# A change to a kernel

A Trainium2 kernel in raw Bass. Each change is traced through the code before it is run; then its result is given, and at the end why.

## The inputs

From the reference program:

~~~python
kernel_name = 'mk_xattn_ffn_d1_seqx_r8_60aa10'
~~~

The reference program's inputs, by name, type and shape:

~~~text
x: float32 [32, 64, 256]
ctx_2048: float32 [32, 64, 256]
mask_BxS2_ik0: int32 [32, 64]
L0_xattn_Wq: float32 [256, 256]
L0_xattn_bq: float32 [256]
L0_xattn_Wk: float32 [256, 256]
L0_xattn_bk: float32 [256]
L0_xattn_Wv: float32 [256, 256]
L0_xattn_bv: float32 [256]
L0_xattn_Wo: float32 [256, 256]
L0_xattn_bo: float32 [256]
L0_xattn_ln_gamma: float32 [256]
L0_xattn_ln_beta: float32 [256]
L0_xattn_residual_scale: float32 []
L0_ffn_gate_w: float32 [8, 256]
L0_ffn_wd: float32 [8, 64, 256]
L0_ffn_bd: float32 [8, 64]
L0_ffn_wu: float32 [8, 256, 64]
L0_ffn_bu: float32 [8, 256]
L0_ffn_ws_d: float32 [64, 256]
L0_ffn_bs_d: float32 [64]
L0_ffn_ws_u: float32 [256, 64]
L0_ffn_bs_u: float32 [256]
~~~

## The kernel

This version passes the check below. Parts that the changes do not touch are left out, as marked.

~~~python
import numpy as np
import concourse.bass as bass
from concourse import mybir
from contextlib import ExitStack
B, S, H = 32, 64, 256
NH, HD = 16, 16
NE, BOT = 8, 64
TOK = B * S
P = 128
KT = H // P
CH = 256
NCH = TOK // CH
TPC = CH // P
BPC = CH // S
PAIRS = NH // 2
PPH = PAIRS // KT
PM = NE * BOT // P
SG = BOT + NE
LN_EPS = 1e-5
SUM_EPS = 1e-8
SCORE_SCALE = 1.0 / float(np.sqrt(HD))
# ... lines 22 to 29 stand in the diff
    ACT = mybir.ActivationFunctionType
    es = ExitStack()
    with es:
        def sb(name, shape, dt=f32):
            return es.enter_context(nc.sbuf_tensor(name, shape, dt))
        def sem(name):
# ... lines 36 to 42 stand in the diff
        wsg_sb = sb("wsg_sb", [P, KT, SG])
# ... lines 44 to 49 stand in the diff
        iota = sb("iota", [P, NE])
        mask_i = sb("mask_i", [P, B], mybir.dt.int32)
        mask_f = sb("mask_f", [P, B])
        e_cap = sb("e_cap", [P, B])
        rs_in, rs, rs2 = sb("rs_in", [P, 1]), sb("rs", [P, 1]), sb("rs2", [P, 1])
        x_sb = sb("x_sb", [P, NCH * TPC * H])
        y_sb = sb("y_sb", [P, NCH * TPC * H])
        ctx_sb = sb("ctx_sb", [P, KT, CH])
        st1, mv1 = sb("st1", [P, TPC, 6]), sb("mv1", [P, TPC, 2])
        ve1, rstd1 = sb("ve1", [P, TPC]), sb("rstd1", [P, TPC])
        nm1, nmr1 = sb("nm1", [P, TPC]), sb("nmr1", [P, TPC])
# ... lines 61 to 78 stand in the diff
        g_sb, gc_sb = sb("g_sb", [P, PM, CH]), sb("gc_sb", [P, PM, CH])
        hs_sb = sb("hs_sb", [P, CH])
        lg_sb = sb("lg_sb", [SG, CH])
        lt_sb, m8 = sb("lt_sb", [P, TPC, NE]), sb("m8", [P, TPC, NE])
        i8 = sb("i8", [P, TPC, NE], mybir.dt.uint32)
        eq0, eq1 = sb("eq0", [P, TPC, NE]), sb("eq1", [P, TPC, NE])
# ... lines 85 to 88 left out
        banks = [es.enter_context(nc.psum_tensor(f"bank{n}", [P, 512], f32)) for n in range(8)]
        b_t, b_q, b_k, b_s, b_pv, b_den, b_o = (banks[0], banks[1], banks[2], banks[3:5], banks[5],
                                                banks[6], banks[7])
        b_t2, b_sg, b_gt, b_d, b_bc, b_u = banks[0], banks[1], banks[2], banks[3:5], banks[5:7], banks[7]
        x0_in, x1_in, xr_in = sem("x0_in"), sem("x1_in"), sem("xr_in")
        ident_in, wq_in, wk_in, wv_in, vec_in = (sem("ident_in"), sem("wq_in"), sem("wk_in"),
                                                 sem("wv_in"), sem("vec_in"))
        mask_in, attn_w_in, ffn_w_in, iota_in = (sem("mask_in"), sem("attn_w_in"), sem("ffn_w_in"),
                                                 sem("iota_in"))
        ctx_in, qbd_in, stored = sem("ctx_in"), sem("qbd_in"), sem("stored")
        zeros_set, pool_const, ones_set, hs_ones, cap_set, rs_set = (
            sem("zeros_set"), sem("pool_const"), sem("ones_set"), sem("hs_ones"), sem("cap_set"),
# ... lines 101 to 107 stand in the diff
        s_psum, e_ready, p_ready = sem("s_psum"), sem("e_ready"), sem("p_ready")
        den_psum, rden_ready, ctxn_ready, o_psum = (sem("den_psum"), sem("rden_ready"),
                                                    sem("ctxn_ready"), sem("o_psum"))
        t_ready, statso_raw, statso = sem("t_ready"), sem("statso_raw"), sem("statso")
        p_veo, p_pwo, xb_ready, coef_o = sem("p_veo"), sem("p_pwo"), sem("xb_ready"), sem("coef_o")
        u_ready, y_ready, stats2_raw, stats2 = (sem("u_ready"), sem("y_ready"), sem("stats2_raw"),
                                                sem("stats2"))
        p_ve2, p_pw2, coef2 = sem("p_ve2"), sem("p_pw2"), sem("coef2")
        h2_ready, t2_psum, h2t_ready = sem("h2_ready"), sem("t2_psum"), sem("h2t_ready")
        sg_psum, lg_ready, lt_psum, lt_ready = (sem("sg_psum"), sem("lg_ready"), sem("lt_psum"),
                                                sem("lt_ready"))
        m8_ready, i8_ready, dl_ready, e2_ready, eq_ready = (sem("m8_ready"), sem("i8_ready"),
                                                            sem("dl_ready"), sem("e2_ready"),
                                                            sem("eq_ready"))
        s12_ready, r1_ready, r2_ready, w_ready, comb_ready = (sem("s12_ready"), sem("r1_ready"),
                                                              sem("r2_ready"), sem("w_ready"),
                                                              sem("comb_ready"))
        ct_psum, ct_ready, hs_ready = sem("ct_psum"), sem("ct_ready"), sem("hs_ready")
        d_psum, bc_psum, g_ready, gc_ready = sem("d_psum"), sem("bc_psum"), sem("g_ready"), sem("gc_ready")
        u_psum, out_ready = sem("u_psum"), sem("out_ready")
        def tile(buf, c, t):
            return buf[:, bass.ds((c * TPC + t) * H, H)]
        def chunk(buf, c):
            return buf[:, bass.ds(c * TPC * H, TPC * H)]
        def held(engine, value):
            return value if isinstance(value, int) else engine.snap(engine.to_reg(value))
        def wait_alone(engine, signal, value, passed):
            engine.wait_ge(passed, 1)
            engine.wait_ge(signal, value)
        block = es.enter_context(nc.Block())
        @block.sync
        def _(sp):
            def load_ctx(c):
                src = ctx_t[0] if isinstance(c, int) and c == 0 else ctx_t[bass.ds(c, 1)]
# ... lines 142 to 153 stand in the diff
            nc.sync.dma_start(xs[:, 0:TPC], xv[:, 0:TPC]).then_inc(x0_in, 16)
            nc.sync.dma_start(ident[:, :], ident_d[:, 0:P]).then_inc(ident_in, 16)
# ... lines 156 to 173 stand in the diff
                                  chunk(y_sb, j).rearrange("p (t d) -> p t d", d=H)).then_inc(stored, 16)
            sp.wait_ge(stored, 16 * NCH)
        @block.tensor
        def _(pe):
            def matmul(o, w, m, first=True, last=True):
                return nc.tensor.matmul(o, w, m, start=first, stop=last)
            def transpose_h(c):
                pe.wait_ge(h_ready, c + 1)
                for k in range(KT):
                    for t in range(TPC):
                        o = k * CH + t * P
                        done = nc.tensor.transpose(b_t[:, o:o + P], h_sb[:, t, k * P:(k + 1) * P],
                                                   ident[:, :])
                done.then_inc(t_psum, 1)
            def project(dst, w, m_sb, done_sem):
                for m in range(KT):
                    for k in range(KT):
                        done = matmul(dst[:, m * CH:(m + 1) * CH], w[:, k, m * P:(m + 1) * P],
                                      m_sb[:, k, :], k == 0, k == KT - 1)
                done.then_inc(done_sem, 1)
            def values(c):
                for b in range(BPC):
                    for k in range(KT):
                        for par in range(2):
                            done = matmul(b_t[S * par:S * par + S, b * P:(b + 1) * P],
# ... lines 199 to 210 stand in the diff
                for hf in range(KT):
                    for j in range(PPH):
                        matmul(b_pv[32 * j:32 * j + 32, (hf * BPC + b) * S:(hf * BPC + b + 1) * S],
                               vbd[:, b, hf * PPH + j, :, :], p_sb[:, b, hf, j, :])
            def denominators(c):
                for j in range(PPH):
                    for hf in range(KT):
                        done = matmul(b_den[32 * j:32 * j + 32, hf * CH:(hf + 1) * CH], ones_bd[:, :],
                                      p_sb[:, :, hf, j, :])
                done.then_inc(den_psum, 1)
            def project_out(c):
                pe.wait_ge(ctxn_ready, c + 1)
                for t in range(TPC):
                    for k in range(KT):
                        done = matmul(b_o[:, t * H:(t + 1) * H], ctxn[:, k, t * P:(t + 1) * P],
                                      wo_sb[:, k, :], k == 0, k == KT - 1)
                done.then_inc(o_psum, 1)
            def queries(c):
                pe.wait_ge(ht_ready, c + 1)
                project(b_q, wq_sb, ht_sb, q_psum)
            def keys_values(c):
# ... lines 232 to 258 stand in the diff
                    for t in range(TPC):
                        o = k * CH + t * P
                        done = nc.tensor.transpose(b_t2[:, o:o + P], h2_sb[:, t, k * P:(k + 1) * P],
                                                   ident[:, :])
                done.then_inc(t2_psum, 1)
            def shared_and_gates(c):
                pe.wait_ge(h2t_ready, c + 1)
                for k in range(KT):
                    done = matmul(b_sg[0:SG, 0:CH], wsg_sb[:, k, :], h2t_sb[:, k, :], k == 0, k == KT - 1)
                done.then_inc(sg_psum, 1)
            def logits_to_tokens(c):
                wait_alone(pe, lg_ready, c + 1, t_psum)
                for t in range(TPC):
                    done = nc.tensor.transpose(b_gt[:, CH + t * NE:CH + (t + 1) * NE],
# ... lines 273 to 279 left out
            def down(c, half):
                for q in range(2):
                    m = 2 * half + q
                    for k in range(KT):
                        done = matmul(b_d[half][:, q * CH:(q + 1) * CH], wdn_sb[:, k, m * P:(m + 1) * P],
                                      h2t_sb[:, k, :], k == 0, k == KT - 1)
                done.then_inc(d_psum, 1)
            def broadcast_combine(c):
                pe.wait_ge(ct_ready, c + 1)
                for half in range(2):
                    for q in range(2):
                        done = matmul(b_bc[half][:, q * CH:(q + 1) * CH], sel_sb[BOT:SG, 2 * half + q, :],
                                      hs_sb[BOT:SG, :])
                    done.then_inc(bc_psum, 1)
            def up(c, t):
                tok = slice(t * P, (t + 1) * P)
                matmul(b_u[:, t * H:(t + 1) * H], hs_sb[0:SG + 1, tok], w5_sb[:, :], True, False)
                for m in range(PM):
                    if t == 0 and m % 2 == 0:
                        pe.wait_ge(gc_ready, 2 * c + m // 2 + 1)
                    done = matmul(b_u[:, t * H:(t + 1) * H], gc_sb[:, m, tok], wup_sb[:, m, :],
                                  False, m == PM - 1)
                return done
            def mix(c, prev, nxt):
                down(c, 0)
                combine_to_rows(c)
                if nxt:
                    transpose_h2(c + 1)
                down(c, 1)
                broadcast_combine(c)
                pe.wait_ge(hs_ready, c + 1)
                if nxt:
                    shared_and_gates(c + 1)
                if prev:
                    pe.wait_ge(out_ready, c)
                up(c, 0)
                if nxt:
                    logits_to_tokens(c + 1)
                up(c, 1).then_inc(u_psum, 1)
            pe.wait_ge(ident_in, 16)
            transpose_h(0)
            pe.wait_ge(wq_in, 16)
            queries(0)
            pe.wait_ge(wk_in, 16)
# ... lines 324 to 340 stand in the diff
            mix(NCH - 1, True, False)
        @block.scalar
        def _(act):
            def normalise(c):
                act.wait_ge(coef1, c + 1)
                for t in range(TPC):
                    done = nc.scalar.activation(h_sb[:, t, :], tile(x_sb, c, t), ACT.Identity,
                                                bias=nmr1[:, t:t + 1], scale=rstd1[:, t:t + 1])
                done.then_inc(h_ready, 1)
            def take_ht(c):
# ... lines 351 to 381 stand in the diff
                    done = nc.scalar.activation(h2_sb[:, t, :], tile(y_sb, c, t), ACT.Identity,
                                                bias=nmr2[:, bass.ds(c * TPC + t, 1)],
                                                scale=rstd2[:, bass.ds(c * TPC + t, 1)])
                done.then_inc(h2_ready, 1)
            def take_h2t(c):
                act.wait_ge(t2_psum, c + 1)
                nc.scalar.activation(h2t_sb[:, :, :].rearrange("p k t -> p (k t)"), b_t2[:, :],
                                     ACT.Copy).then_inc(h2t_ready, 1)
            def gelu_shared(c):
                act.wait_ge(sg_psum, c + 1)
                nc.scalar.activation(hs_sb[0:BOT, :], b_sg[0:BOT, 0:CH], ACT.Gelu,
                                     bias=vec_sb[0:BOT, C_BS:C_BS + 1]).then_inc(hs_ready, 1)
            def gelu(c, half):
                act.wait_ge(d_psum, 2 * c + half + 1)
                for q in range(2):
                    m = 2 * half + q
                    done = nc.scalar.activation(g_sb[:, m, :], b_d[half][:, q * CH:(q + 1) * CH], ACT.Gelu,
                                                bias=vec_sb[:, C_BD + m:C_BD + m + 1])
                done.then_inc(g_ready, 1)
            def mix(c, nxt):
                if nxt:
                    normalise2(c + 1)
                gelu(c, 0)
                gelu(c, 1)
                if nxt:
                    take_h2t(c + 1)
                    act.wait_ge(u_psum, c + 1)
                    gelu_shared(c + 1)
# ... lines 410 to 417 stand in the diff
            nc.scalar.dma_start(wo_sb[:, :, :], wo).then_inc(attn_w_in, 16)
            nc.scalar.dma_start(bo_sb[:, :], bo.partition_broadcast(P)).then_inc(attn_w_in, 16)
            nc.scalar.dma_start(gamma_sb[:, :], gamma.partition_broadcast(P)).then_inc(attn_w_in, 16)
            nc.scalar.dma_start(beta_sb[:, :], beta.partition_broadcast(P)).then_inc(attn_w_in, 16)
# ... lines 422 to 434 stand in the diff
            mix(NCH - 1, False)
        @block.vector
        def _(dve):
            V = nc.vector
            def stats_x(c, n):
                for t in range(TPC):
                    done = V.bn_stats(st1[:, t, :], tile(x_sb, c, t))
                done.then_inc(stats1_raw, 1)
                wait_alone(dve, stats1_raw, n, stats1_raw)
                for t in range(TPC):
                    done = V.bn_aggr(mv1[:, t, :], st1[:, t, :])
                done.then_inc(stats1, 1)
            def cap(c, b):
                dve.wait_ge(e_ready, BPC * c + b + 1)
# ... lines 449 to 464 stand in the diff
                dve.wait_ge(rden_ready, c + 1)
                V.tensor_tensor(ctxn[:, :, :].rearrange("p k t -> p (k t)"), b_pv[:, :], rden[:, :],
# ... lines 467 to 496 stand in the diff
                wait_alone(dve, stats2_raw, c + 1, stats1_raw)
                for t in range(TPC):
                    done = V.bn_aggr(mv2[:, t, :], st2[:, t, :])
                done.then_inc(stats2, 1)
            def attend(c, prev, nxt):
                if nxt:
                    stats_x(c + 1, held(dve, c + 2))
                cap(c, 0)
                cap(c, 1)
                if prev:
# ... lines 507 to 517 stand in the diff
            def choose(c):
                dve.wait_ge(lt_psum, c + 1)
                V.tensor_copy(lt_sb[:, :, :].rearrange("p t e -> p (t e)"),
                              b_gt[:, CH:CH + TPC * NE]).then_inc(lt_ready, 1)
                wait_alone(dve, lt_ready, c + 1, stats1_raw)
                for t in range(TPC):
                    done = V.max(m8[:, t, :], lt_sb[:, t, :])
                done.then_inc(m8_ready, 1)
                dve.wait_ge(m8_ready, c + 1)
                V.tensor_tensor(dl[:, :].unsqueeze(2), m8[:, :, 1:2], m8[:, :, 0:1],
                                ALU.subtract).then_inc(dl_ready, 1)
                for t in range(TPC):
                    done = V.max_index(i8[:, t, :], m8[:, t, :], lt_sb[:, t, :])
                done.then_inc(i8_ready, 1)
                dve.wait_ge(i8_ready, c + 1)
                for n, eq in enumerate((eq0, eq1)):
                    done = V.tensor_tensor(eq[:, :, :], iota[:, :].unsqueeze(1).broadcast_to([P, TPC, NE]),
                                           i8[:, :, n:n + 1].broadcast_to([P, TPC, NE]), ALU.is_equal)
                done.then_inc(eq_ready, 1)
            def combine(c):
                dve.wait_ge(e2_ready, c + 1)
                V.tensor_scalar(s12[:, :], e2[:, :], 1.0, None, ALU.add).then_inc(s12_ready, 1)
                dve.wait_ge(s12_ready, c + 1)
                V.reciprocal(r1[:, :], s12[:, :]).then_inc(r1_ready, 1)
                dve.wait_ge(r1_ready, c + 1)
                V.tensor_tensor(r2[:, :], e2[:, :], r1[:, :], ALU.mult).then_inc(r2_ready, 1)
                dve.wait_ge(r2_ready, c + 1)
                dve.wait_ge(eq_ready, c + 1)
                V.tensor_tensor(w0[:, :, :], eq0[:, :, :], r1[:, :].unsqueeze(2).broadcast_to([P, TPC, NE]),
                                ALU.mult)
                V.tensor_tensor(w1[:, :, :], eq1[:, :, :], r2[:, :].unsqueeze(2).broadcast_to([P, TPC, NE]),
# ... lines 549 to 555 stand in the diff
                    dve.wait_ge(bc_psum, 2 * c + half + 1)
                    dve.wait_ge(g_ready, 2 * c + half + 1)
                    V.tensor_tensor(gc_sb[:, 2 * half:2 * half + 2, :].rearrange("p m t -> p (m t)"),
                                    g_sb[:, 2 * half:2 * half + 2, :].rearrange("p m t -> p (m t)"),
                                    b_bc[half][:, :], ALU.mult).then_inc(gc_ready, 1)
# ... lines 561 to 574 stand in the diff
            for par in range(2):
# ... lines 576 to 582 stand in the diff
            V.tensor_scalar(mask_f[:, :], mask_f[:, :], 0.5, E_HI, ALU.is_gt, ALU.mult).then_inc(cap_set, 1)
            dve.wait_ge(rs_set, 1)
# ... lines 585 to 609 stand in the diff
            def coef_x(c, n):
                wait_alone(pool, stats1, n, pool_const)
                G.tensor_scalar(ve1[:, :].unsqueeze(2), mv1[:, :, 1:2], LN_EPS, 1.0, ALU.add,
                                ALU.mult).then_inc(p_ve1, 1)
                wait_alone(pool, p_ve1, n, pool_const)
                G.tensor_scalar(nm1[:, :].unsqueeze(2), mv1[:, :, 0:1], -1.0, 0.0, ALU.mult,
                                ALU.add).then_inc(p_nm1, 1)
                pool.wait_ge(p_nm1, c + 1)
# ... lines 618 to 639 stand in the diff
                G.tensor_scalar(nm2[:, :].unsqueeze(2), mv2[:, :, 0:1], -1.0, 0.0, ALU.mult,
                                ALU.add).then_inc(p_nm2, 1)
                pool.wait_ge(p_nm2, c + 1)
                G.tensor_tensor(rstd2[:, bass.ds(c * TPC, TPC)], ve2[:, :], neg_half[:, :],
                                ALU.pow).then_inc(p_pw2, 1)
# ... lines 645 to 661 stand in the diff
                pool.wait_ge(e2_ready, c + 1)
            for n, (dst, value) in enumerate(((neg_half, -0.5), (base_e, float(np.e)))):
                G.memset(dst[:, :], value).then_inc(pool_const, 1)
                pool.wait_ge(pool_const, n + 1)
            coef_x(0, 1)
            pool.wait_ge(coef1, 1)
            attend(0, False, True)
            pool.wait_ge(xr_in, 16)
            pool.wait_ge(attn_w_in, 16 * 4)
# ... lines 671 to 681 stand in the diff
        return w.T.reshape(-1, P, n).transpose(1, 0, 2)
    a = {k: np.asarray(v) for k, v in i.items()}
    d = {}
    d["x"] = a["x"].reshape(TOK, H)
    d["ctx_t"] = a["ctx_2048"].reshape(NCH, CH, KT, P).transpose(0, 3, 2, 1)
    d["mask_t"] = a["mask_BxS2_ik0"].T
    for n in "qko":
# ... lines 689 to 699 stand in the diff
    d["wup"] = a["L0_ffn_wu"].transpose(0, 2, 1).reshape(PM, P, H).transpose(1, 0, 2)
    d["wsu"] = a["L0_ffn_ws_u"].T
    d["bu"] = a["L0_ffn_bu"]
    d["bsu"] = a["L0_ffn_bs_u"].reshape(1, H)
    d["ident_d"] = np.concatenate([np.eye(P, dtype=np.float32),
                                   np.tile(np.arange(NE, dtype=np.float32), (P, 1))], axis=1)
    sel = np.zeros((NE, PM, P), np.float32)
# ... lines 707 to 710 left out
def kernel(**inputs):
# ... lines 712 to 716 left out
    for name in _ORDER:
# ... lines 718 to 720 left out
    args.append(nc.dram_tensor("out_y", (TOK, H), mybir.dt.float32, kind="ExternalOutput").ap())
    xattn_moe(nc, *args)
    r = run_bass_kernel_spmd(nc, [arrays], core_ids=[0])
    return r.results[0]["out_y"].reshape(B, S, H)
~~~

## The check

Each version is built for the chip and then run in the instruction-level simulator with its race detector on. The run must end, and the outputs must be finite and agree with the reference within bounds. A version can fail by a data race, a semaphore race, a deadlock, NaN or inf, wrong values, a read of memory that it has not written, or a refusal by the build. The simulator fills memory that was never written with NaN and refuses most reads of bytes that still belong to an earlier tile.

## Change 1, to the kernel above

~~~diff
--- before.py
+++ after.py
@@ -22,8 +22,8 @@
 E_HI = float(np.exp(50.0))
 E_LO = float(np.exp(-50.0))
 RES_MAX = 0.3
-C_BQ, C_BK, C_BD, C_BS, C_N = 0, KT, 2 * KT, 2 * KT + PM, 2 * KT + PM + 1
-def xattn_moe(nc, x, ctx_t, mask_t, wq, wk, wv, wo, bv, bo, gamma, beta, rscale, vecs,
+C_BQ, C_BK, C_BV, C_BD, C_BS, C_N = 0, KT, 2 * KT, 3 * KT, 3 * KT + PM, 3 * KT + PM + 1
+def xattn_moe(nc, x, ctx_t, mask_t, wq, wk, wv, wo, bo, gamma, beta, rscale, vecs,
               wdn, wsg, wup, wsu, bu, bsu, ident_d, sel_d, out):
     f32 = mybir.dt.float32
     ALU = mybir.AluOpType
@@ -36,7 +36,6 @@
             return es.enter_context(nc.semaphore(name))
         wq_sb, wk_sb, wo_sb = sb("wq_sb", [P, KT, H]), sb("wk_sb", [P, KT, H]), sb("wo_sb", [P, KT, H])
         wv_sb = sb("wv_sb", [P, KT, 2, P])
-        bv_sb = sb("bv_sb", [P, P])
         bo_sb, gamma_sb, beta_sb = sb("bo_sb", [P, H]), sb("gamma_sb", [P, H]), sb("beta_sb", [P, H])
         vec_sb = sb("vec_sb", [P, C_N])
         wdn_sb = sb("wdn_sb", [P, KT, NE * BOT])
@@ -44,6 +43,7 @@
         wup_sb = sb("wup_sb", [P, PM, H])
         w5_sb = sb("w5_sb", [SG + 1, H])
         ident = sb("ident", [P, P])
+        wobv_sb = sb("wobv_sb", [P, H])
         sel_sb = sb("sel_sb", [SG, PM, P])
         ones_bd = sb("ones_bd", [P, 32])
         neg_half, base_e = sb("neg_half", [P, TPC]), sb("base_e", [P, TPC])
@@ -61,18 +61,18 @@
         h_sb = sb("h_sb", [P, TPC, H])
         ht_sb = sb("ht_sb", [P, KT, CH])
         qt_sb, kt_sb = sb("qt_sb", [P, KT, CH]), sb("kt_sb", [P, KT, CH])
-        qbd = sb("qbd", [P, KT, 2, PPH, CH])
+        qbd = sb("qbd", [P, 2, KT, 2, PPH, CH])
         vbd = sb("vbd", [P, BPC, PAIRS, 2, HD])
         e_sb = sb("e_sb", [P, 2, PAIRS * S])
         p_sb = sb("p_sb", [P, BPC, KT, PPH, S])
         rden = sb("rden", [P, KT * CH])
         ctxn = sb("ctxn", [P, KT, CH])
-        t_sb, u_sb, xb_sb = sb("t_sb", [P, TPC, H]), sb("u_sb", [P, TPC, H]), sb("xb_sb", [P, TPC, H])
+        u_sb = sb("u_sb", [P, TPC, H])
         sto, mvo = sb("sto", [P, TPC, 6]), sb("mvo", [P, TPC, 2])
-        veo, pwo, coef = sb("veo", [P, TPC]), sb("pwo", [P, TPC]), sb("coef", [P, TPC])
+        veo, pwo = sb("veo", [P, TPC]), sb("pwo", [P, TPC])
+        mean_o, coef_d = sb("mean_o", [P, NCH * TPC]), sb("coef_d", [P, NCH * TPC])
         st2, mv2 = sb("st2", [P, TPC, 6]), sb("mv2", [P, TPC, 2])
         ve2, nm2 = sb("ve2", [P, TPC]), sb("nm2", [P, TPC])
-        pw2 = sb("pw2", [P, TPC])
         rstd2, nmr2 = sb("rstd2", [P, NCH * TPC]), sb("nmr2", [P, NCH * TPC])
         h2_sb = sb("h2_sb", [P, TPC, H])
         h2t_sb = sb("h2t_sb", [P, KT, CH])
@@ -101,7 +101,8 @@
             sem("rs_set"))
         stats1_raw, stats1, p_ve1, p_pw1, coef1 = (sem("stats1_raw"), sem("stats1"), sem("p_ve1"),
                                                    sem("p_pw1"), sem("coef1"))
-        p_nm1, p_nm2 = sem("p_nm1"), sem("p_nm2")
+        p_nm1, p_nm2, p_mo = sem("p_nm1"), sem("p_nm2"), sem("p_mo")
+        bias_psum, bias_ready = sem("bias_psum"), sem("bias_ready")
         h_ready, t_psum, ht_ready = sem("h_ready"), sem("t_psum"), sem("ht_ready")
         q_psum, k_psum, v_psum = sem("q_psum"), sem("k_psum"), sem("v_psum")
         qt_ready, kt_ready, vbd_ready = sem("qt_ready"), sem("kt_ready"), sem("vbd_ready")
@@ -142,12 +143,12 @@
                 if not (isinstance(c, int) and c == 0):
                     src = src.rearrange("a p k t -> (a p) k t")
                 nc.sync.dma_start(ctx_sb[:, :, :], src).then_inc(ctx_in, 16)
-            def spread_q(c):
+            def spread_q(c, slot):
                 sp.wait_ge(qt_ready, c + 1)
                 for par in range(2):
                     for j in range(PPH):
                         r = HD * (2 * j + par)
-                        nc.sync.dma_start(qbd[r:r + HD, :, par, j, :],
+                        nc.sync.dma_start(qbd[r:r + HD, slot, :, par, j, :],
                                           qt_sb[r:r + HD, :, :]).then_inc(qbd_in, 16)
             xv = x.rearrange("(n p) d -> p n d", p=P)
             xs = x_sb[:, :].rearrange("p (n d) -> p n d", d=H)
@@ -156,18 +157,23 @@
             nc.sync.dma_start(wq_sb[:, :, :], wq).then_inc(wq_in, 16)
             load_ctx(0)
             nc.sync.dma_start(xs[:, TPC:2 * TPC], xv[:, TPC:2 * TPC]).then_inc(x1_in, 16)
-            sp.wait_ge(zeros_set, 2)
-            spread_q(0)
+            sp.wait_ge(zeros_set, 1)
+            spread_q(0, 0)
             nc.sync.dma_start(xs[:, 2 * TPC:], xv[:, 2 * TPC:]).then_inc(xr_in, 16)
             nc.sync.dma_start(iota[:, :], ident_d[:, P:P + NE]).then_inc(iota_in, 16)
             for dst, src in ((wdn_sb[:, :, :], wdn), (wsg_sb[:, :, :], wsg), (wup_sb[:, :, :], wup),
                              (w5_sb[0:BOT, :], wsu), (w5_sb[BOT:SG, :], bu), (w5_sb[SG:SG + 1, :], bsu),
                              (sel_sb[BOT:SG, :, :], sel_d)):
                 nc.sync.dma_start(dst, src).then_inc(ffn_w_in, 16)
-            with nc.sync.Fori(0, NCH - 1) as i:
-                sp.wait_ge(v_psum, i + 1)
-                load_ctx(i + 1)
-                spread_q(i + 1)
+            def prepare(c, slot):
+                sp.wait_ge(v_psum, c)
+                load_ctx(c)
+                spread_q(c, slot)
+            sp.wait_ge(zeros_set, 2)
+            with nc.sync.Fori(1, NCH - 1, 2) as i:
+                prepare(i, 1)
+                prepare(i + 1, 0)
+            prepare(NCH - 1, 1)
             with nc.sync.Fori(0, NCH) as j:
                 sp.wait_ge(out_ready, j + 1)
                 nc.sync.dma_start(out[bass.ds(j * CH, CH), :].rearrange("(t p) d -> p t d", p=P),
@@ -199,12 +205,12 @@
                                           ctx_sb[:, k, b * S:(b + 1) * S], wv_sb[:, k, par, :],
                                           k == 0, k == KT - 1)
                 done.then_inc(v_psum, 1)
-            def scores(c, b):
+            def scores(b, slot):
                 for hf in range(KT):
                     for par in range(2):
                         done = matmul(b_s[b % 2][S * par:S * par + S, hf * 256:(hf + 1) * 256],
                                       kt_sb[:, hf, b * S:(b + 1) * S],
-                                      qbd[:, hf, par, :, b * S:(b + 1) * S])
+                                      qbd[:, slot, hf, par, :, b * S:(b + 1) * S])
                 done.then_inc(s_psum, 1)
             def weigh(c, b):
                 pe.wait_ge(p_ready, BPC * c + b + 1)
@@ -232,27 +238,32 @@
                 pe.wait_ge(ctx_in, 16 * (c + 1))
                 project(b_k, wk_sb, ctx_sb, k_psum)
                 values(c)
-            def attend(c, prev, nxt):
+            def attend(c, slot, prev, nxt):
                 pe.wait_ge(qbd_in, 16 * 2 * PPH * (c + 1))
                 pe.wait_ge(kt_ready, c + 1)
-                scores(c, 0)
-                scores(c, 1)
+                scores(0, slot)
+                scores(1, slot)
+                if nxt:
+                    transpose_h(c + 1)
                 if prev:
                     project_out(c - 1)
+                if nxt:
+                    queries(c + 1)
                 pe.wait_ge(vbd_ready, c + 1)
                 weigh(c, 0)
-                if nxt:
-                    transpose_h(c + 1)
-                scores(c, 2)
+                scores(2, slot)
                 weigh(c, 1)
-                scores(c, 3)
-                if nxt:
-                    queries(c + 1)
+                scores(3, slot)
                 weigh(c, 2)
                 weigh(c, 3)
                 denominators(c)
                 if nxt:
                     keys_values(c + 1)
+            def bias_through_wo():
+                for k in range(KT):
+                    done = matmul(b_o[:, 0:H], vec_sb[:, C_BV + k:C_BV + k + 1].broadcast_to([P, P]),
+                                  wo_sb[:, k, :], k == 0, k == KT - 1)
+                done.then_inc(bias_psum, 1)
             def transpose_h2(c):
                 pe.wait_ge(h2_ready, c + 1)
                 for k in range(KT):
@@ -324,17 +335,21 @@
             pe.wait_ge(wv_in, 16)
             keys_values(0)
             pe.wait_ge(ones_set, 2)
-            attend(0, False, True)
+            attend(0, 0, False, True)
+            pe.wait_ge(vec_in, 16)
             pe.wait_ge(attn_w_in, 16 * 4)
-            with nc.tensor.Fori(1, NCH - 1) as i:
-                attend(i, True, True)
-            attend(NCH - 1, True, False)
+            bias_through_wo()
+            pe.wait_ge(bias_ready, 1)
+            with nc.tensor.Fori(1, NCH - 1, 2) as i:
+                attend(i, 1, True, True)
+                attend(i + 1, 0, True, True)
+            attend(NCH - 1, 1, True, False)
             pe.wait_ge(ffn_w_in, 16 * 7)
             transpose_h2(0)
             shared_and_gates(0)
             logits_to_tokens(0)
             project_out(NCH - 1)
-            pe.wait_ge(y_ready, NCH)
+            pe.wait_ge(t_ready, NCH)
             mix(0, False, True)
             with nc.tensor.Fori(1, NCH - 1) as j:
                 mix(j, True, True)
@@ -351,31 +366,40 @@
                 act.wait_ge(t_psum, c + 1)
                 nc.scalar.activation(ht_sb[:, :, :].rearrange("p k t -> p (k t)"), b_t[:, :],
                                      ACT.Copy).then_inc(ht_ready, 1)
-            def take_qk(c):
+            def take_q(c):
                 act.wait_ge(q_psum, c + 1)
                 for m in range(KT):
                     done = nc.scalar.activation(qt_sb[:, m, :], b_q[:, m * CH:(m + 1) * CH], ACT.Identity,
                                                 bias=vec_sb[:, C_BQ + m:C_BQ + m + 1])
                 done.then_inc(qt_ready, 1)
+            def take_kv(c):
                 act.wait_ge(k_psum, c + 1)
                 for m in range(KT):
                     done = nc.scalar.activation(kt_sb[:, m, :], b_k[:, m * CH:(m + 1) * CH], ACT.Identity,
                                                 bias=vec_sb[:, C_BK + m:C_BK + m + 1])
                 done.then_inc(kt_ready, 1)
+                act.wait_ge(v_psum, c + 1)
+                for par in range(2):
+                    r = slice(S * par, S * par + S)
+                    done = nc.scalar.activation(vbd[r, :, :, par, :].rearrange("p b q d -> p (b q) d"),
+                                                b_t[r, :].rearrange("p (b d) -> p b d", d=HD), ACT.Copy)
+                done.then_inc(vbd_ready, 1)
             def exp(c, b):
                 act.wait_ge(s_psum, BPC * c + b + 1)
                 nc.scalar.activation(e_sb[:, b % 2, :], b_s[b % 2][:, :], ACT.Exp,
                                      scale=SCORE_SCALE).then_inc(e_ready, 1)
             def attend(c, nxt):
                 exp(c, 0)
+                if nxt:
+                    normalise(c + 1)
                 exp(c, 1)
                 if nxt:
-                    normalise(c + 1)
                     take_ht(c + 1)
+                    take_q(c + 1)
                 exp(c, 2)
                 exp(c, 3)
                 if nxt:
-                    take_qk(c + 1)
+                    take_kv(c + 1)
             def normalise2(c):
                 act.wait_ge(coef2, c + 1)
                 for t in range(TPC):
@@ -410,8 +434,6 @@
             nc.scalar.dma_start(vec_sb[:, :], vecs).then_inc(vec_in, 16)
             nc.scalar.dma_start(wk_sb[:, :, :], wk).then_inc(wk_in, 16)
             nc.scalar.dma_start(wv_sb[:, :, :, :], wv).then_inc(wv_in, 16)
-            nc.scalar.dma_start(bv_sb[0:S, :], bv[0].partition_broadcast(S)).then_inc(mask_in, 16)
-            nc.scalar.dma_start(bv_sb[S:P, :], bv[1].partition_broadcast(S)).then_inc(mask_in, 16)
             nc.scalar.dma_start(mask_i[0:S, :], mask_t).then_inc(mask_in, 16)
             nc.scalar.dma_start(mask_i[S:P, :], mask_t).then_inc(mask_in, 16)
             nc.scalar.dma_start(rs_in[:, :], rscale.partition_broadcast(P)).then_inc(mask_in, 16)
@@ -422,13 +444,14 @@
             normalise(0)
             take_ht(0)
             act.wait_ge(vec_in, 16)
-            take_qk(0)
+            take_q(0)
+            act.wait_ge(hs_ones, 1)
+            take_kv(0)
             with nc.scalar.Fori(0, NCH - 1) as i:
                 attend(i, True)
             attend(NCH - 1, False)
             normalise2(0)
             take_h2t(0)
-            act.wait_ge(hs_ones, 1)
             gelu_shared(0)
             with nc.scalar.Fori(0, NCH - 1) as j:
                 mix(j, True)
@@ -449,16 +472,6 @@
                 V.tensor_scalar(p_sb[:, b, :, :, :].rearrange("p h j s -> p (h j s)"), e_sb[:, b % 2, :],
                                 e_cap[:, bass.ds(c * BPC + b, 1)], E_LO, ALU.min,
                                 ALU.max).then_inc(p_ready, 1)
-            def take_v(c):
-                dve.wait_ge(v_psum, c + 1)
-                for par in range(2):
-                    r = slice(S * par, S * par + S)
-                    done = V.tensor_tensor(
-                        vbd[r, :, :, par, :],
-                        b_t[r, :].rearrange("p (b q d) -> p b q d", b=BPC, d=HD),
-                        bv_sb[r, :].rearrange("p (q d) -> p q d", d=HD).unsqueeze(1).broadcast_to(
-                            [S, BPC, PAIRS, HD]), ALU.add)
-                done.then_inc(vbd_ready, 1)
             def divide(c):
                 dve.wait_ge(den_psum, c + 1)
                 V.reciprocal(rden[:, :], b_den[:, :]).then_inc(rden_ready, 1)
@@ -467,30 +480,32 @@
                                 ALU.mult).then_inc(ctxn_ready, 1)
             def delta_stats(c):
                 dve.wait_ge(o_psum, c + 1)
-                V.tensor_tensor(t_sb[:, :, :], b_o[:, :].rearrange("p (t d) -> p t d", d=H),
-                                bo_sb[:, :].unsqueeze(1).broadcast_to([P, TPC, H]),
+                V.tensor_tensor(chunk(y_sb, c).rearrange("p (t d) -> p t d", d=H),
+                                b_o[:, :].rearrange("p (t d) -> p t d", d=H),
+                                wobv_sb[:, :].unsqueeze(1).broadcast_to([P, TPC, H]),
                                 ALU.add).then_inc(t_ready, 1)
                 wait_alone(dve, t_ready, c + 1, stats1_raw)
                 for t in range(TPC):
-                    done = V.bn_stats(sto[:, t, :], t_sb[:, t, :])
+                    done = V.bn_stats(sto[:, t, :], tile(y_sb, c, t))
                 done.then_inc(statso_raw, 1)
                 wait_alone(dve, statso_raw, c + 1, stats1_raw)
                 for t in range(TPC):
                     done = V.bn_aggr(mvo[:, t, :], sto[:, t, :])
                 done.then_inc(statso, 1)
             def add_delta(c):
-                dve.wait_ge(statso, c + 1)
-                for t in range(TPC):
-                    done = V.scalar_tensor_tensor(u_sb[:, t, :], t_sb[:, t, :], mvo[:, t, 0:1],
+                dve.wait_ge(coef_o, c + 1)
+                for t in range(TPC):
+                    n = bass.ds(c * TPC + t, 1)
+                    done = V.scalar_tensor_tensor(u_sb[:, t, :], tile(y_sb, c, t), mean_o[:, n],
                                                   gamma_sb[:, :], ALU.subtract, ALU.mult)
                 done.then_inc(u_ready, 1)
                 dve.wait_ge(u_ready, c + 1)
-                dve.wait_ge(coef_o, c + 1)
-                for t in range(TPC):
-                    done = V.scalar_tensor_tensor(tile(y_sb, c, t), u_sb[:, t, :], coef[:, t:t + 1],
-                                                  xb_sb[:, t, :], ALU.mult, ALU.add)
+                for t in range(TPC):
+                    n = bass.ds(c * TPC + t, 1)
+                    done = V.scalar_tensor_tensor(tile(y_sb, c, t), u_sb[:, t, :], coef_d[:, n],
+                                                  tile(x_sb, c, t), ALU.mult, ALU.add)
                 done.then_inc(y_ready, 1)
-                wait_alone(dve, y_ready, c + 1, stats1_raw)
+                wait_alone(dve, y_ready, held(dve, c + 1), stats1_raw)
                 for t in range(TPC):
                     done = V.bn_stats(st2[:, t, :], tile(y_sb, c, t))
                 done.then_inc(stats2_raw, 1)
@@ -507,11 +522,7 @@
                     delta_stats(c - 1)
                 cap(c, 2)
                 cap(c, 3)
-                if prev:
-                    add_delta(c - 1)
                 divide(c)
-                if nxt:
-                    take_v(c + 1)
             def take_logits(c):
                 dve.wait_ge(sg_psum, c + 1)
                 V.tensor_copy(lg_sb[BOT:SG, :], b_sg[BOT:SG, 0:CH]).then_inc(lg_ready, 1)
@@ -549,7 +560,7 @@
                                 ALU.mult).then_inc(w_ready, 1)
                 dve.wait_ge(w_ready, c + 1)
                 V.tensor_tensor(comb[:, :, :], w0[:, :, :], w1[:, :, :], ALU.add).then_inc(comb_ready, 1)
-            def mix(c, nxt):
+            def mix(c, nxt, after):
                 dve.wait_ge(ct_psum, c + 1)
                 V.tensor_copy(hs_sb[BOT:SG, :], b_gt[0:NE, 0:CH]).then_inc(ct_ready, 1)
                 for half in range(2):
@@ -561,14 +572,16 @@
                 if nxt:
                     take_logits(c + 1)
                     choose(c + 1)
+                if after:
+                    add_delta(c + 2)
                 dve.wait_ge(u_psum, c + 1)
                 V.tensor_tensor(chunk(y_sb, c), b_u[:, :], chunk(y_sb, c), ALU.add).then_inc(out_ready, 1)
                 if nxt:
                     combine(c + 1)
-            V.memset(qbd[:, 0, :, :, :], 0.0).then_inc(zeros_set, 1)
             dve.wait_ge(x0_in, 16)
             stats_x(0, 1)
-            V.memset(qbd[:, 1, :, :, :], 0.0).then_inc(zeros_set, 1)
+            V.memset(qbd[:, 0, :, :, :, :], 0.0).then_inc(zeros_set, 1)
+            V.memset(qbd[:, 1, :, :, :, :], 0.0).then_inc(zeros_set, 1)
             V.memset(vbd[:, :, :, :, :], 0.0)
             V.memset(ones_bd[:, :], 0.0).then_inc(ones_set, 1)
             dve.wait_ge(ones_set, 1)
@@ -576,7 +589,7 @@
                 done = V.memset(ones_bd[S * par:S * par + S, HD * par:HD * par + HD], 1.0 + SUM_EPS)
             done.then_inc(ones_set, 1)
             V.memset(hs_sb[BOT:P, :], 1.0).then_inc(hs_ones, 1)
-            dve.wait_ge(mask_in, 16 * 5)
+            dve.wait_ge(mask_in, 16 * 3)
             V.tensor_copy(mask_f[:, :], mask_i[:, :]).then_inc(cap_set, 1)
             V.tensor_scalar(rs[:, :], rs_in[:, :], 0.0, RES_MAX, ALU.max, ALU.min).then_inc(rs_set, 1)
             dve.wait_ge(cap_set, 1)
@@ -585,25 +598,28 @@
             V.tensor_tensor(rs2[:, :], rs[:, :], rs[:, :], ALU.mult).then_inc(rs_set, 1)
             dve.wait_ge(cap_set, 2)
             V.tensor_scalar(e_cap[:, :], mask_f[:, :], E_LO, None, ALU.max).then_inc(cap_set, 1)
-            dve.wait_ge(hs_ones, 1)
-            take_v(0)
             dve.wait_ge(x1_in, 16)
             dve.wait_ge(cap_set, 3)
             attend(0, False, True)
             dve.wait_ge(xr_in, 16)
             dve.wait_ge(attn_w_in, 16 * 4)
+            dve.wait_ge(bias_psum, 1)
+            V.tensor_tensor(wobv_sb[:, :], b_o[:, 0:H], bo_sb[:, :], ALU.add).then_inc(bias_ready, 1)
+            dve.wait_ge(bias_ready, 1)
             with nc.vector.Fori(1, NCH - 1) as i:
                 attend(i, True, True)
+            add_delta(0)
             attend(NCH - 1, True, False)
+            add_delta(1)
             take_logits(0)
             delta_stats(NCH - 1)
-            add_delta(NCH - 1)
             dve.wait_ge(iota_in, 16)
             choose(0)
             combine(0)
-            with nc.vector.Fori(0, NCH - 1) as j:
-                mix(j, True)
-            mix(NCH - 1, False)
+            with nc.vector.Fori(0, NCH - 2) as j:
+                mix(j, True, True)
+            mix(NCH - 2, True, False)
+            mix(NCH - 1, False, False)
         @block.gpsimd
         def _(pool):
             G = nc.gpsimd
@@ -618,22 +634,26 @@
                 G.tensor_tensor(rstd1[:, :], ve1[:, :], neg_half[:, :], ALU.pow).then_inc(p_pw1, 1)
                 pool.wait_ge(p_pw1, c + 1)
                 G.tensor_tensor(nmr1[:, :], nm1[:, :], rstd1[:, :], ALU.mult).then_inc(coef1, 1)
-            def x_plus_beta(c):
-                G.tensor_tensor(xb_sb[:, :, :], chunk(x_sb, c).rearrange("p (t d) -> p t d", d=H),
+            def coef_delta(c):
+                pool.wait_ge(h_ready, c + 1)
+                G.tensor_tensor(chunk(x_sb, c).rearrange("p (t d) -> p t d", d=H),
+                                chunk(x_sb, c).rearrange("p (t d) -> p t d", d=H),
                                 beta_sb[:, :].unsqueeze(1).broadcast_to([P, TPC, H]),
                                 ALU.add).then_inc(xb_ready, 1)
-            def coef_delta(c):
                 wait_alone(pool, xb_ready, c + 1, pool_const)
                 pool.wait_ge(statso, c + 1)
                 G.tensor_scalar(veo[:, :].unsqueeze(2), mvo[:, :, 1:2], rs2[:, 0:1], LN_EPS, ALU.mult,
                                 ALU.add).then_inc(p_veo, 1)
                 pool.wait_ge(p_veo, c + 1)
+                G.tensor_copy(mean_o[:, bass.ds(c * TPC, TPC)].unsqueeze(2), mvo[:, :, 0:1]).then_inc(p_mo, 1)
+                pool.wait_ge(p_mo, c + 1)
                 G.tensor_tensor(pwo[:, :], veo[:, :], neg_half[:, :], ALU.pow).then_inc(p_pwo, 1)
-                wait_alone(pool, p_pwo, c + 1, pool_const)
-                G.tensor_scalar(coef[:, :], pwo[:, :], rs[:, 0:1], 0.0, ALU.mult, ALU.add).then_inc(coef_o, 1)
+                pool.wait_ge(p_pwo, c + 1)
+                G.tensor_tensor(coef_d[:, bass.ds(c * TPC, TPC)], pwo[:, :],
+                                rs[:, 0:1].broadcast_to([P, TPC]), ALU.mult).then_inc(coef_o, 1)
+                pool.wait_ge(coef_o, c + 1)
             def coef_y(c):
-                wait_alone(pool, coef_o, c + 1, pool_const)
-                pool.wait_ge(stats2, c + 1)
+                wait_alone(pool, stats2, c + 1, pool_const)
                 G.tensor_scalar(ve2[:, :].unsqueeze(2), mv2[:, :, 1:2], LN_EPS, 1.0, ALU.add,
                                 ALU.mult).then_inc(p_ve2, 1)
                 wait_alone(pool, p_ve2, c + 1, pool_const)
@@ -645,17 +665,13 @@
                 pool.wait_ge(p_pw2, c + 1)
                 G.tensor_tensor(nmr2[:, bass.ds(c * TPC, TPC)], nm2[:, :], rstd2[:, bass.ds(c * TPC, TPC)],
                                 ALU.mult).then_inc(coef2, 1)
+                pool.wait_ge(coef2, c + 1)
             def attend(c, prev, nxt):
                 if nxt:
                     coef_x(c + 1, held(pool, c + 2))
                     pool.wait_ge(coef1, c + 2)
                 if prev:
-                    deltas(c - 1)
-            def deltas(c):
-                x_plus_beta(c)
-                coef_delta(c)
-                coef_y(c)
-                pool.wait_ge(coef2, c + 1)
+                    coef_delta(c - 1)
             def exp_difference(c):
                 pool.wait_ge(dl_ready, c + 1)
                 G.tensor_tensor(e2[:, :], base_e[:, :], dl[:, :], ALU.pow).then_inc(e2_ready, 1)
@@ -671,11 +687,16 @@
             pool.wait_ge(rs_set, 2)
             with nc.gpsimd.Fori(1, NCH - 1) as i:
                 attend(i, True, True)
+            coef_y(0)
             attend(NCH - 1, True, False)
-            deltas(NCH - 1)
-            with nc.gpsimd.Fori(0, NCH) as j:
-                exp_difference(j)
-_ORDER = ["x", "ctx_t", "mask_t", "wq", "wk", "wv", "wo", "bv", "bo", "gamma", "beta", "rscale", "vecs",
+            coef_y(1)
+            coef_delta(NCH - 1)
+            exp_difference(0)
+            with nc.gpsimd.Fori(0, NCH - 2) as j:
+                exp_difference(j + 1)
+                coef_y(j + 2)
+            exp_difference(NCH - 1)
+_ORDER = ["x", "ctx_t", "mask_t", "wq", "wk", "wv", "wo", "bo", "gamma", "beta", "rscale", "vecs",
           "wdn", "wsg", "wup", "wsu", "bu", "bsu", "ident_d", "sel_d"]
 def _layout(i):
     def rows(w, n):
@@ -689,11 +710,11 @@
         d["w" + n] = rows(a["L0_xattn_W" + n], H)
     wv = rows(a["L0_xattn_Wv"], H).reshape(P, KT, PAIRS, 2, HD)
     d["wv"] = wv.transpose(0, 1, 3, 2, 4).reshape(P, KT, 2, P)
-    d["bv"] = a["L0_xattn_bv"].reshape(PAIRS, 2, HD).transpose(1, 0, 2).reshape(2, P)
     d["bo"], d["gamma"], d["beta"] = a["L0_xattn_bo"], a["L0_xattn_ln_gamma"], a["L0_xattn_ln_beta"]
     d["rscale"] = a["L0_xattn_residual_scale"].reshape(1)
     bs = a["L0_ffn_bs_d"]
     d["vecs"] = np.concatenate([a["L0_xattn_bq"].reshape(KT, P), a["L0_xattn_bk"].reshape(KT, P),
+                                a["L0_xattn_bv"].reshape(KT, P),
                                 a["L0_ffn_bd"].reshape(PM, P), np.concatenate([bs, bs])[None]]).T
     d["wdn"] = rows(a["L0_ffn_wd"].reshape(NE * BOT, H), NE * BOT)
     d["wsg"] = rows(np.concatenate([a["L0_ffn_ws_d"], a["L0_ffn_gate_w"]]), SG)
~~~

### Trace

1. Inventory, in diff order.
- Constants: C_BV inserted at 2·KT=4, C_BD=6, C_BS=10, C_N=11; the `bv` argument leaves.
- Buffers: bv_sb, t_sb, xb_sb, coef, pw2 leave; wobv_sb, mean_o and coef_d arrive; qbd doubles to two slots.
- Semaphores p_mo, bias_psum, bias_ready are new.
- SP: spread_q takes a slot, zeros_set waits move, the loop steps by 2.
- PE: attend is reordered; bias_through_wo writes b_o; the tail waits t_ready instead of y_ready.
- ACT: take_qk splits and the V copy moves in.
- DVE: take_v leaves, delta_stats writes y_sb, add_delta moves later, mostly into the FFN phase.
- Pool: coef_delta adds beta to x_sb in place; coef_y is deferred.
- Host: vecs gains bv.

2. Sizes. NCH = 2048/256 = 8, TPC=2, BPC=4, PPH=4. qbd was 2·2·4·256·4 = 16 KiB per partition and becomes 32 KiB. Removed: bv_sb 0.5, t_sb 2, xb_sb 2 KiB; added wobv_sb 1 KiB. Net growth is about 12.5 KiB. Printed buffers: wq/wk/wo/wv 8, bo/gamma/beta 3, wdn 4, wsg 0.6, wup 4, w5 1, wobv 1, ident 0.5, sel 2, x 16, y 16, ctx 2, h 2, ht 2, qt/kt 4, qbd 32, vbd 4·8·2·16·4=4, e 4, p 4, rden 2, ctxn 2, u 2, h2 2, h2t 2, g/gc 8, hs/lg 2. The sum is near 130 KiB, far under 208.

3. Layout of vecs. Rows are bq 2, bk 2, bv 2, bd 4, bs 1 = 11 = C_N. bv reshaped (KT,P) makes column C_BV+k hold features kP..kP+127. wo_sb[:,k,:] holds input rows kP+p, by `rows`. The stationary operand `vec_sb[:, C_BV+k].broadcast_to([P,P])` gives out[m,n] = sum_p bv[kP+p]·wo[kP+p,n] on every row. Is dropping bv before the softmax division exact? Denominator weights are 1+SUM_EPS, so weights sum to 1/(1+1e-8); the bias error is negligible. A zero-step stationary read is along the free dimension, with partitions from dim 0, which fits the Trainium skill's SBUF page. The ctxn feature order matches wo through output partition 32j + par·16 + d, equal to h·16+d within a half.

4. SP loop. `Fori(1, NCH-1, 2)` gives i=1,3,5: prepare 1..6, then prepare(7,1). Slots: odd 1, even 0. PE: attend(0,0), loop i=1,3,5 doing 1..6, attend(7,1). They agree. qbd_in wait: 16·2·4·(c+1) = 128(c+1), and spread_q issues 8 DMAs. May spread_q(c+1) be in flight while PE waits for qbd_in of c, so that increments mix? spread_q(c+1) follows qt_ready c+2, whose take_q(c+1) waits q_psum from queries(c+1), issued on PE inside attend(c) after its qbd_in wait 128(c+1). So the spread starts after that wait passed. ctx_in is alike: prepare(c) waits v_psum c, and PE values(c-1) comes after the ctx_in wait 16c.

5. qbd slot reuse: spread_q(c+1, slot s) overwrites the slot of c-1. It follows queries(c+1) in attend(c), after scores(·) of c-1 on PE; matmuls complete in program order, so q_psum covers them. For the race detector it is the same engine's completion. Next, qt_sb overwritten by take_q(c+1) while spread_q(c) reads it: take_q(c+1) waits q_psum c+2, after PE passed qbd_in 128(c+1), so those DMAs landed.
Zeros: slot 0's memset increments zeros_set to 1; SP waits 1, then 2 before the loop. wait_ge 1 while a second increment can come is from one in-order engine, the first fulfilling it. But SP waits ≥1 when value may be 2: a monotone count by one engine.
DVE order change: stats_x precedes the memsets; stats_x needs only x0_in.

6. b_t (bank 0) now: transpose_h(c+1) moves before weigh(c,0). Is V(c) in b_t still being read? ACT's take_kv(c) ends with vbd_ready c+1, but PE in attend(c) waits vbd_ready only after transpose_h(c+1) and queries(c+1). transpose_h(c+1) waits h_ready c+2. normalise(c+1) on ACT is issued after exp(c,0), itself after take_kv(c) in ACT's queue. ACT is strict FIFO, so h_ready c+2 increments after take_kv(c)'s copy completed: the ACT copy and normalise complete in order. For c=0: take_kv(0), exp(0,0), normalise(1). Closed by FIFO. A detector wanting explicit semaphores would still see h_ready from the same engine after it.
Reverse: values(c+1) writes b_t after take_ht(c+1) read it: PE in keys_values comes after queries(c+1), which waits ht_ready c+2. Good.

7. b_q, b_k: project(b_q) for c+1 needs take_q(c) done. ACT take_q(c) precedes h_ready c+2. b_k for c+1: take_kv(c) done by kt_ready. kt_sb overwritten by take_kv(c+1) after k_psum c+2, issued after scores of c. vbd overwritten after v_psum c+2, after weigh(c,3). First trip: the vbd memset is on DVE, and `act.wait_ge(hs_ones, 1)` precedes take_kv(0); hs_ones follows the vbd memset on DVE in order. ones_set 2 is awaited by PE. hs_ones also covered the later hs_sb use.

8. V copy shapes. Destination vbd[r,:,:,par,:] is [64,4,8,16], rearranged "p b q d -> p (b q) d"; b step is 256 elements, q step 32, with 8·32=256, so b and q merge. Source b_t[r] is 512 columns = 32·16. The order is b·128 + q·16 + d. Matches.

9. Scores banks: scores(0), scores(1) at the head of attend(c) write b_s[0], b_s[1]. The reads of exp(c-1,2), exp(c-1,3) precede kt_ready c+1 on ACT. scores(2) after weigh(c,0), which waits p_ready and so e_ready. Good. e_sb reuse: exp(c,2) after s_psum from scores(2), after p_ready. exp(c+1,0) after scores(c+1), after p_ready of c,3. Good.

10. ACT/PE deadlock trial: PE attend(c): scores 0,1; transpose_h waits h_ready c+2; ACT: exp0, normalise waits coef1 c+2; Pool coef_x(c+1) waits stats1 c+2; DVE attend(c) begins with stats_x(c+1). Pool attend(c) first does coef_x(c+1), then coef_delta(c-1), which waits statso; DVE delta_stats(c-1) waits o_psum c, from project_out(c-1) after transpose_h. No cycle. DVE divide(c) waits den_psum. ctxn_ready c is produced in attend(c-1). Good.
st1/mv1 reuse: stats_x(c+1) overwrites mv1 read by coef_x(c). DVE reaches attend(c) after e_ready of chunk c-1's exp 2,3, later than normalise(c) in ACT order, thus coef1 c+1. For c=0, DVE's stats_x(1) overwrites mv1 of chunk 0; nothing else before it on DVE waits for coef1? The prologue formerly had take_v(0), waiting v_psum 1.

11. That removed wait deserves its own trace. take_v(0) waited v_psum ≥ 1; PE's keys_values(0) follows queries(0), which waits ht_ready 1 ← h_ready 1 ← coef1 1. It thus ordered Pool's coef_x(0) reads of mv1 before stats_x(1)'s bn_aggr. Now DVE passes: x0_in, stats_x(0,1), memsets, mask_in 48, cap_set/rs_set waits, x1_in, cap_set 3, then attend(0): stats_x(1, 2) writes st1 then mv1. None of these waits depends on Pool: the printed prologue has mask and rs sets by DVE itself. Pool reads mv1[:,:,1:2] in ve1 after stats1≥1 and mv1[:,:,0:1] in nm1. The write of mv1 has waited only stats1_raw 2, self-made. x1_in: SP issues it after load_ctx(0), with no Pool wait. Can omitted lines add one? All prologue lines between are shown: the two between `cap_set,1` and rs2 (the second is `dve.wait_ge(rs_set, 1)`) stand in the printed kernel, not in the diff. So nothing orders Pool's reads of mv1 with DVE's second bn_aggr: a write-after-read hazard in SBUF.

12. Could another semaphore close it? In the loop, attend(c) for c≥1 follows e_ready, which is after normalise. For c=0 no such chain. `stats1` also: coef_x(0) waits stats1 ≥ 1 while increment 2 may come unordered, though from one engine in order. Timewise qbd memsets of 4096 fp32 elements each separate them, but a detector that tracks order is not closed by time. Does `pool_const` tie in? Only Pool uses it.

13. The rest, briefly. y_sb as delta store: tile c written by delta_stats(c), read by add_delta after coef_o. x_sb in place: Pool waits h_ready c+1 and stats_x(c) is earlier. mvo reuse: delta_stats(c) overwrites mvo; Pool's coef_delta(c-1) reads it. DVE attend(c+1) has e_ready(c+1,0) and h chains: normalise(c+2) needs coef_x(c+2), queued on Pool after coef_delta(c-1) in attend(c); exps 0,1 of c+1 follow take_q(c+1), whose coef_x(c+1) precedes coef_delta(c-1) in Pool order. delta_stats(c) waits o_psum c+1, from project_out(c), after transpose_h(c+2) waiting h_ready c+3, hence coef1 c+3, in Pool after coef_delta(c-1). Closed until the last: delta_stats(6) in attend(7), where PE has no transpose; but add_delta(0) earlier waits coef_o only 1. Pool reading mvo for coef_delta(5) is in attend(6). delta_stats(6) waits o_psum 7 from project_out(6) with no transpose_h(8): nothing visible makes coef_delta(5) finish. A second open reuse of the same kind. delta_stats(7) after add_delta(1), whose coef_o wait is 2, likewise does not cover coef_delta(6).

14. Forecast: values would be right on ordinary timings, and build and space close. The accesses of mv1 in the prologue and mvo at the tail are left without an order, so a data race report is the likely first failure, with mv1 met first.

Verdict before the run: it fails with a data race (chance of passing: 14 in 100).

### Result

The version failed with a data race.

~~~text
RaceCondition: Single-core race (core 0)
WRITE(mv1) without proper synchronization with prior op READ(mv1) which is Pool instruction #8, but this WRITE is only synchronized with Pool instructions through #4.
Prior Instruction I-1320 :  PL TensorScalarPtr wait:S[stats1]>=1 out=[dt.float32@ve1_set:[[2, 128], [1, 2]]] in=[dt.float32@mv1_set+1:[[4, 128], [2, 2]], 0.00001, 1] op0=AluOpType.add reverse0=False op1=AluOpType.mult reverse1=False apply_transpose=False is_tensor_scalar_addr=False is_scalar_tensor_tensor=False is_tensor_tensor_scan=False negate_second_output=False  update:S[p_ve1]++1
Current Instruction I-947 : DVE BNStatsAggregate wait:S[stats1_raw]>=2 out=[dt.float32@mv1_set:[[4, 128], [1, 2]]] in=[dt.float32@st1_set:[[12, 128], [1, 6]]] 
~~~

## Trying a fix

Step 11 found it: DVE's `stats1_raw` ≥ 2 aggregate rewrites `mv1` while Pool #8 reads it. Waiting on `h_ready` also guards `rstd1` and `nmr1`. Step 13's `mvo` reuses need `coef_o` 6 and 7; the latter also guards `mv2` in `add_delta(1)`.

~~~diff
--- before.py
+++ after.py
@@ -601,4 +601,5 @@
             dve.wait_ge(x1_in, 16)
             dve.wait_ge(cap_set, 3)
+            dve.wait_ge(h_ready, 1)
             attend(0, False, True)
             dve.wait_ge(xr_in, 16)
@@ -610,5 +611,7 @@
                 attend(i, True, True)
             add_delta(0)
+            dve.wait_ge(coef_o, NCH - 2)
             attend(NCH - 1, True, False)
+            dve.wait_ge(coef_o, NCH - 1)
             add_delta(1)
             take_logits(0)
~~~

`h_ready` 1 follows `coef1` 1, so Pool's reads and ACT's scale reads precede the second statistics. `coef_o` 6 and 7 order the last `mvo` rewrites, and Pool's earlier `coef_y(0)` precedes count 7. Every producer can run before its new wait, so no cycle appears. The remaining risk is another fault hidden by the first, perhaps in the reordered bank 0 accesses or the zero-step stationary operand. Chance of passing: 80 in 100.

The patched version passed the check.

The run bears out the combined patch, not any wait alone; it was not run on a chip. The patch cures the printed fault and closes the `mvo`, `rstd1`, `nmr1` and `mv2` reuses. It orders slightly early: `coef_o` 6 also holds `cap(7, 0)` and `cap(7, 1)`, though only the `mvo` aggregate in `delta_stats(6)` needs it, and `h_ready` 1 also holds the `st1` statistics. That overlap is given up; the change's reordering stays.

## Why change 1 failed

A single-buffered tile may be rewritten by one engine only after the other engine's last read is ordered before the write. The rule is in the message and agrees with the Trainium skill's overview: engines run independently and only semaphores order them. Before the change, the `v_psum` wait in `take_v(0)` carried that order.

On a chip the order is truly missing, but the two `qbd` memsets, 4096 elements each at one per cycle, put over 8 µs between the accesses. Whether Pool could lag that far is not run, so harm is unclear.

The trace in hindsight. Step 11 decided it, by tracing the wait that left with `take_v(0)`. One number in step 2 is false: "e 4, p 4" gives `p_sb` 4 KiB, but [4, 2, 4, 64] fp32 is 8 KiB, so the sum is near 134.

Step 13's second fault, `mvo` overwritten by `delta_stats(6)` and `delta_stats(7)`, was not named by the message; the patched version closes it with the `coef_o` waits. The trace did not examine `nmr1` and `rstd1`, which `coef_x(1)` rewrites while `normalise(0)` may read them. The same removal opened that, and `dve.wait_ge(h_ready, 1)` closes it, since `coef_x(1)` waits for the `stats1` increment that follows.

Step 13 also passed over `mv2`: `add_delta(1)` rewrites it after waiting only for `coef_o` 2, which Pool reaches before `coef_y(0)` reads `mv2`. Count 7 comes from `coef_delta(6)`, after `coef_y(0)` on Pool, so `dve.wait_ge(coef_o, NCH - 1)` closes that.

To carry over. When a block is moved to another engine, or to a later place on its own engine as `add_delta` was, list the waits it held. Then check each single-buffered tile that is rewritten after the block's old place, by that engine or by one that waits on it. The last read by another engine must still be ordered before that write, above all in the prologue before the steady-state chain exists and in the tail after it ends.
